# Rescheduling of row loads, hidden-row transposes, deviation stores and layernorm statistics across the sync, Vector and GpSimd streams

A Trainium2 kernel in raw Bass, reviewed for correctness before it was run.

## The reference

~~~python
import numpy as np
import jax
import jax.numpy as jnp
def _softmax(x, axis=-1):
    return jax.nn.softmax(x, axis=axis)
def _gelu(x):
    return jax.nn.gelu(x, approximate=True)
def _silu(x):
    return jax.nn.silu(x)
def _sigmoid(x):
    return jax.nn.sigmoid(x)
def _layernorm(x, axis=-1, eps=1e-05):
    m = jnp.mean(x, axis=axis, keepdims=True)
    v = jnp.var(x, axis=axis, keepdims=True)
    return (x - m) / jnp.sqrt(v + eps)
def _scatter_add(tgt, idx, src, axis=0):
    return tgt.at[idx].add(src)
def _segment_sum(src, seg, n):
    return jax.ops.segment_sum(src, seg, n)
kernel_name = 'mk_sandwich_d1_jaxref_r2_2a031b'
def setup_inputs(seed: int=0):
    np.random.seed(seed)
    _w = jnp.asarray
    def _L0_attn_setup():
        import jax, jax.numpy as jnp
        import numpy as np
        NEG = 10000.0
        key = jax.random.key(seed)
        ks = jax.random.split(key, 5)
        B, S, D = (2, 1024, 512)
        std = 1.0 / np.sqrt(D)
        return {'x': jax.random.normal(ks[0], (B, S, D), dtype=jnp.float32), 'Wq': jax.random.normal(ks[1], (D, D), dtype=jnp.float32) * std, 'bq': jnp.zeros((D,), jnp.float32), 'Wk': jax.random.normal(ks[2], (D, D), dtype=jnp.float32) * std, 'bk': jnp.zeros((D,), jnp.float32), 'Wv': jax.random.normal(ks[3], (D, D), dtype=jnp.float32) * std, 'bv': jnp.zeros((D,), jnp.float32), 'Wo': jax.random.normal(ks[4], (D, D), dtype=jnp.float32) * std, 'bo': jnp.zeros((D,), jnp.float32)}
    _L0_attn_in = _L0_attn_setup()
    def _L0_ffn_setup():
        import jax, jax.numpy as jnp
        import numpy as np
        B, L, C1, C2, K, K_IN = (4, 512, 512, 512, 32, 32)
        BN_EPS = 1e-05
        def _gated_bottleneck(x2d, conv_w, conv_b, gamma, beta, lin_w, lin_b):
            n = x2d.shape[0]
            g = conv_w.shape[0]
            xc = jnp.einsum('ngf,gf->ng', x2d.reshape(n, g, 4), conv_w) + conv_b
            mean = jnp.mean(xc, axis=0)
            var = jnp.mean((xc - mean) ** 2, axis=0)
            xn = (xc - mean) * jax.lax.rsqrt(var + BN_EPS) * gamma + beta
            xa = jax.nn.gelu(xn, approximate=False)
            return xa @ lin_w.T + lin_b
        key = jax.random.key(seed)
        ks = jax.random.split(key, 8)
        g = C1 // 4
        w_std = (2.0 / C2) ** 0.5
        lin_std = (1.0 / g) ** 0.5
        return {'x': jax.random.normal(ks[0], (B, L, C1), jnp.float32), 'weight': jax.random.normal(ks[1], (C1, C2), jnp.float32) * w_std, 'bias': jnp.zeros((C2,), jnp.float32), 'so_conv_w': jax.random.normal(ks[2], (g, 4), jnp.float32) * 0.5, 'so_conv_b': jnp.zeros((g,), jnp.float32), 'so_gamma': jnp.ones((g,), jnp.float32), 'so_beta': jnp.zeros((g,), jnp.float32), 'so_lin_w': jax.random.normal(ks[3], (C2, g), jnp.float32) * lin_std, 'so_lin_b': jnp.zeros((C2,), jnp.float32), 'si_conv_w': jax.random.normal(ks[4], (g, 4), jnp.float32) * 0.5, 'si_conv_b': jnp.zeros((g,), jnp.float32), 'si_gamma': jnp.ones((g,), jnp.float32), 'si_beta': jnp.zeros((g,), jnp.float32), 'si_lin_w': jax.random.normal(ks[5], (C1, g), jnp.float32) * lin_std, 'si_lin_b': jnp.zeros((C1,), jnp.float32)}
    _L0_ffn_in = _L0_ffn_setup()
    _d = {'L0_attn_x': _L0_attn_in['x'], 'L0_attn_Wq': _L0_attn_in['Wq'], 'L0_attn_bq': _L0_attn_in['bq'], 'L0_attn_Wk': _L0_attn_in['Wk'], 'L0_attn_bk': _L0_attn_in['bk'], 'L0_attn_Wv': _L0_attn_in['Wv'], 'L0_attn_bv': _L0_attn_in['bv'], 'L0_attn_Wo': _L0_attn_in['Wo'], 'L0_attn_bo': _L0_attn_in['bo'], 'L0_ffn_weight': _L0_ffn_in['weight'], 'L0_ffn_bias': _L0_ffn_in['bias'], 'L0_ffn_so_conv_w': _L0_ffn_in['so_conv_w'], 'L0_ffn_so_conv_b': _L0_ffn_in['so_conv_b'], 'L0_ffn_so_gamma': _L0_ffn_in['so_gamma'], 'L0_ffn_so_beta': _L0_ffn_in['so_beta'], 'L0_ffn_so_lin_w': _L0_ffn_in['so_lin_w'], 'L0_ffn_so_lin_b': _L0_ffn_in['so_lin_b'], 'L0_ffn_si_conv_w': _L0_ffn_in['si_conv_w'], 'L0_ffn_si_conv_b': _L0_ffn_in['si_conv_b'], 'L0_ffn_si_gamma': _L0_ffn_in['si_gamma'], 'L0_ffn_si_beta': _L0_ffn_in['si_beta'], 'L0_ffn_si_lin_w': _L0_ffn_in['si_lin_w'], 'L0_ffn_si_lin_b': _L0_ffn_in['si_lin_b']}
    _x0 = _d['L0_attn_x']
    _d['L0_attn_x'] = jax.random.normal(jax.random.fold_in(jax.random.key(seed), 1), (4, 2048, 512), dtype=_x0.dtype)
    del _x0
    return _d
def reference(L0_attn_x, L0_attn_Wq, L0_attn_bq, L0_attn_Wk, L0_attn_bk, L0_attn_Wv, L0_attn_bv, L0_attn_Wo, L0_attn_bo, L0_ffn_weight, L0_ffn_bias, L0_ffn_so_conv_w, L0_ffn_so_conv_b, L0_ffn_so_gamma, L0_ffn_so_beta, L0_ffn_so_lin_w, L0_ffn_so_lin_b, L0_ffn_si_conv_w, L0_ffn_si_conv_b, L0_ffn_si_gamma, L0_ffn_si_beta, L0_ffn_si_lin_w, L0_ffn_si_lin_b):
    def _L0_attn_ref(x, Wq, bq, Wk, bk, Wv, bv, Wo, bo):
        import jax, jax.numpy as jnp
        import numpy as np
        NEG = 10000.0
        q = jax.nn.relu(x @ Wq + bq)
        k = jax.nn.relu(x @ Wk + bk)
        v = jax.nn.relu(x @ Wv + bv)
        D = q.shape[-1]
        e = jnp.einsum('bqd,bkd->bqk', q, k) / jnp.sqrt(jnp.float32(D))
        S = e.shape[-1]
        causal = (jnp.arange(S)[None, :] > jnp.arange(S)[:, None]).astype(e.dtype)
        e = e - NEG * causal[None, :, :]
        e = jnp.exp(e - jnp.max(e, axis=-1, keepdims=True))
        attn = e / jnp.sum(e, axis=-1, keepdims=True)
        y = jnp.einsum('bqk,bkd->bqd', attn, v)
        return jax.nn.relu(y @ Wo + bo)
    def _L0_ffn_ref(x, weight, bias, so_conv_w, so_conv_b, so_gamma, so_beta, so_lin_w, so_lin_b, si_conv_w, si_conv_b, si_gamma, si_beta, si_lin_w, si_lin_b):
        import jax, jax.numpy as jnp
        import numpy as np
        B, L, C1, C2, K, K_IN = (4, 512, 512, 512, 32, 32)
        BN_EPS = 1e-05
        def _gated_bottleneck(x2d, conv_w, conv_b, gamma, beta, lin_w, lin_b):
            n = x2d.shape[0]
            g = conv_w.shape[0]
            xc = jnp.einsum('ngf,gf->ng', x2d.reshape(n, g, 4), conv_w) + conv_b
            mean = jnp.mean(xc, axis=0)
            var = jnp.mean((xc - mean) ** 2, axis=0)
            xn = (xc - mean) * jax.lax.rsqrt(var + BN_EPS) * gamma + beta
            xa = jax.nn.gelu(xn, approximate=False)
            return xa @ lin_w.T + lin_b
        b, l, c1 = x.shape
        c2 = weight.shape[1]
        x2d = x.reshape(b * l, c1)
        bi = jnp.arange(b)[:, None, None]
        li = jnp.arange(l)[None, :, None]
        score_out = jax.nn.softmax(_gated_bottleneck(x2d, so_conv_w, so_conv_b, so_gamma, so_beta, so_lin_w, so_lin_b).reshape(b, l, c2), axis=-1)
        s_v_out, s_i_out = jax.lax.top_k(score_out, K)
        full = jnp.einsum('blc,co->blo', x, weight)
        out_k = jnp.take_along_axis(full, s_i_out, axis=-1) * s_v_out
        out_branch = jnp.zeros((b, l, c2), x.dtype).at[bi, li, s_i_out].add(out_k)
        score_in = jax.nn.softmax(_gated_bottleneck(x2d, si_conv_w, si_conv_b, si_gamma, si_beta, si_lin_w, si_lin_b).reshape(b, l, c1), axis=-1)
        s_v_in, s_i_in = jax.lax.top_k(score_in, K_IN)
        x_gated = jnp.take_along_axis(x, s_i_in, axis=-1) * s_v_in
        x_sparse = jnp.zeros((b, l, c1), x.dtype).at[bi, li, s_i_in].add(x_gated)
        in_branch = jnp.einsum('blc,co->blo', x_sparse, weight)
        return out_branch + in_branch + bias
    x = L0_attn_x
    x = x + _layernorm(_L0_attn_ref(_layernorm(x, axis=-1), L0_attn_Wq, L0_attn_bq, L0_attn_Wk, L0_attn_bk, L0_attn_Wv, L0_attn_bv, L0_attn_Wo, L0_attn_bo), axis=-1)
    x = x + _layernorm(_L0_ffn_ref(_layernorm(x, axis=-1), L0_ffn_weight, L0_ffn_bias, L0_ffn_so_conv_w, L0_ffn_so_conv_b, L0_ffn_so_gamma, L0_ffn_so_beta, L0_ffn_so_lin_w, L0_ffn_so_lin_b, L0_ffn_si_conv_w, L0_ffn_si_conv_b, L0_ffn_si_gamma, L0_ffn_si_beta, L0_ffn_si_lin_w, L0_ffn_si_lin_b), axis=-1)
    return x
_drawn_inputs = setup_inputs
def setup_inputs(seed=0):
    import zlib
    import numpy as np
    out = dict(_drawn_inputs(seed))
    spreads = {'L0_attn_bq': (0.0, 0.8),
     'L0_attn_bk': (0.0, 0.8),
     'L0_attn_bv': (0.0, 0.1),
     'L0_attn_bo': (0.0, 0.1),
     'L0_ffn_bias': (0.0, 0.1),
     'L0_ffn_so_conv_b': (0.0, 0.8),
     'L0_ffn_so_gamma': (1.0, 0.6),
     'L0_ffn_so_beta': (0.0, 0.8),
     'L0_ffn_so_lin_b': (0.0, 0.8),
     'L0_ffn_si_conv_b': (0.0, 0.8),
     'L0_ffn_si_gamma': (1.0, 0.6),
     'L0_ffn_si_beta': (0.0, 0.8),
     'L0_ffn_si_lin_b': (0.0, 0.8)}
    factors = {'L0_ffn_weight': 3.065,
     'L0_ffn_so_conv_w': 4.731,
     'L0_ffn_so_lin_w': 4.507,
     'L0_ffn_si_conv_w': 4.934,
     'L0_ffn_si_lin_w': 4.665}
    for name, (base, spread) in spreads.items():
        noise = np.random.default_rng([zlib.crc32(name.encode()), seed]).standard_normal(out[name].shape)
        drawn = base * np.exp(spread * noise) if base else spread * noise
        out[name] = jnp.asarray(drawn.astype(out[name].dtype))
    for name, factor in factors.items():
        out[name] = (out[name] * factor).astype(out[name].dtype)
    return out
~~~

## The kernel before

This version passed the check below.

Parts that the change does not touch are left out, as marked.

~~~python
from contextlib import ExitStack
import numpy as np
import concourse.bass as bass
from concourse import mybir
F32 = mybir.dt.float32
F16 = mybir.dt.float16
ALU = mybir.AluOpType
ACT = mybir.ActivationFunctionType
AX = mybir.AxisListType
P = 128
B, S, D = 4, 2048, 512
G = D // 4
C = D // P
TILES = S // P
GROUP = 4
GROUPS = TILES // GROUP
TOPK = 32
EPS = 1e-5
NEG = 10000.0
W_SCALE = 2.0 ** 8
A_SCALE = 2.0 ** 5
P_SCALE = 2.0 ** 13
QKV_DOWN = A_SCALE / (W_SCALE * W_SCALE)
S_SCALE = 1.0 / (A_SCALE * A_SCALE * float(np.sqrt(np.float32(D))))
V_DOWN = 1.0 / W_SCALE
O_GAIN = P_SCALE * A_SCALE
FF_SCALE = W_SCALE * W_SCALE
def chunks_of(t):
    return t // GROUP + 1
NG = B * GROUPS
TS = B * TILES
HALF = 8
HALVES = HALF * (NG + 1) + 5
VQK = ("v", "q", "k")
W_PIECES = ((2, 0, 128), (2, 128, 512), (0, 0, 512), (1, 0, 512), (3, 0, 512))
# ... lines 36 to 41 left out
FIRST = len(VQK) * C
QUARTERS = 7
H_STEPS = 11
# ... lines 45 to 56 left out
def stages(H):
    g, h = divmod(H, HALF)
    kind, c = (VQK + ("vo",))[h // 2], 2 * (h % 2)
    if g >= NG:
        return []
    if g and kind != "vo":
        return [("products", kind, g, h % 2)]
    return [(kind, g, c), (kind, g, c + 1)]
def s_tile(H):
    g, h = divmod(H, HALF)
    if h == 7 and g < NG:
        return GROUP * g
    if h in (0, 2, 4) and 0 < g <= NG:
        return GROUP * (g - 1) + 1 + h // 2
    return None
def pv_tile(H):
    g, h = divmod(H, HALF)
    if h in (1, 3, 5, 6) and 0 < g <= NG:
        return GROUP * (g - 1) + (1, 3, 5, 6).index(h)
    return None
def due(H, lag):
    g, h = divmod(H - lag, HALF)
    if h in (2, 3, 5, 6) and 0 < g <= NG:
        return GROUP * (g - 1) + (2, 3, 5, 6).index(h)
    return None
def opening(g):
    return 0 < g <= NG and GROUP * (g - 1) % TILES == 0
def pe_items(H):
    attention = []
    if s_tile(H) is not None:
        attention = [("s", s_tile(H), j) for j in range(chunks(s_tile(H)))]
    if pv_tile(H) is not None:
        attention = [("pv", pv_tile(H), j) for j in range(chunks(pv_tile(H)))]
    items = stages(H) + attention if H % HALF < 2 else attention + stages(H)
    if opening(H // HALF) and H % HALF == 6:
        items = stages(H)[:1] + attention + stages(H)[1:]
    if due(H, 4) == 0:
# ... lines 94 to 103 left out
def layer_block(nc, x, wqkvo, bqkv, bo, ffw, ffb, linw, linb, convw, chan, ident, negid, mask, out):
    ctx = ExitStack()
    with ctx:
        def sem(name):
            return ctx.enter_context(nc.semaphore(name))
        def sig(name, step=1):
            return Count(sem(name), step)
        x1_d = nc.dram_tensor("x1_scratch", [TS, P, D], F32, kind="Internal").ap()
        h2_d = nc.dram_tensor("h2_scratch", [TS, P, D], F32, kind="Internal").ap()
        wc_d = nc.dram_tensor("wc_scratch", [len(VQK), P, QUARTERS, 1024], F16, kind="Internal").ap()
        xc_d = nc.dram_tensor("xc_scratch", [TS, P, 2 * P], F32, kind="Internal").ap()
        x_t = x.rearrange("b (t p) d -> (b t) p d", p=P)
        psum = ctx.enter_context(nc.psum_tensor("psum", [P, 8, 512], F32))
        M_BANK = [psum[:, n, :] for n in range(6)]
        Y_BANK = [psum[:, n, :] for n in (6, 7)]
        def keep(name, shape, dt):
            return ctx.enter_context(nc.sbuf_tensor(name, shape, dt))
# ... lines 121 to 127 left out
        with ExitStack() as actx:
            def sa(name, shape, dt):
                return actx.enter_context(nc.sbuf_tensor(name, shape, dt))
# ... lines 131 to 169 left out
        with ExitStack() as bctx:
            def sc(name, shape, dt):
                return bctx.enter_context(nc.sbuf_tensor(name, shape, dt))
# ... lines 173 to 226 left out
        A_BANK, C_BANK, B_BANK = M_BANK[0:3]
        P_BANKS = (A_BANK, C_BANK, B_BANK, A_BANK, C_BANK, A_BANK, B_BANK)
# ... lines 229 to 290 left out
        OWN = TS - GROUP
        SHORT = TS - 2
# ... lines 293 to 330 left out
        LAG_IN, LAG_STAT, LAG_NORM, LAG_OUT = 2, 3, 4, 5
        TOP_STEPS = 2 * (2 * (TOPK // 8) - 1)
# ... lines 333 to 371 left out
        LAST = TS - 1
# ... lines 373 to 378 left out
        L_BANK = [psum[:, n, :] for n in (0, 1)]
        HT_BANK, XT_BANK = psum[:, 2, :], psum[:, 3, :]
        F_BANK, I_BANK = psum[:, 4, :], psum[:, 5, :]
        X_BANKS = psum[:, 6:8, :].rearrange("p b (t r n) -> p (b t) r n", t=2, r=2)
        S_BANK = psum[:, 5, :]
        ct_ps = sig("ct_ps")
        OUT, IN = 0, 1
        PREP = HALF * NG
        def gelu_at(n):
            return n // GROUP + 1
        def live(i, lag):
            return 0 <= i - lag < TS
        with nc.Block() as block:
            @block.sync
            def _(sp):
                def load_x(g, j):
                    if g == 1:
                        sp.wait_ge(rows_ps.sem, rows_ps.at(j))
                    elif g > 1:
                        sp.wait_ge(h_lo.sem, h_lo.at(H_STEPS * (g - 1) - 1))
                    sp.dma_start(xg[:, j, :], x_t[GROUP * g + j]).then_inc(xg_in[j].sem, 16)
                def transpose_h(g, *qs):
                    for q in qs:
                        if q < 4 and g > 2:
                            sp.wait_ge(vqk_ps.sem, vqk_ps.at(product_at("k", g - 2, q)))
                        if q >= 4 and g > 1:
                            sp.wait_ge(vqk_ps.sem, vqk_ps.at(product_at("k", g - 1, q)))
                        sp.wait_ge(h_lo.sem, h_lo.at(H_STEPS * (g - 1) + (0, 3, 1, 6, 8, 9, 10)[q]))
                        for a in range(2):
                            dst = hT_early[:, g % 2, q, a] if q < 4 else hT_late[:, q - 4, a]
                            sp.dma_start_transpose(dst.rearrange("p c (t n) -> p (c t) n", t=2), hhl[:, q % 4, a, :]) \
                                .then_inc(hT_in[(0, 0, 1, 1, 2, 2, 3)[q]].sem, 16)
                def store_mixed(kind):
                    n = VQK.index(kind)
                    w = "qkv".index(kind)
                    sp.wait_ge(w_lo_ok.sem, w_lo_ok.at(5 + n))
                    for p, whole, j, i in ((0, w_first[:, :, w], 0, 0), (2, w_first[:, :, w], 1, 0), (6, w_first[:, :, w], 1, 1),
                                           (1, mixed[kind], 1, 1), (3, mixed[kind], 0, 0), (4, mixed[kind], 1, 0),
                                           (5, mixed[kind], 0, 1)):
                        for a in range(2):
                            sp.dma_start(wc_d[n, :, p, 512 * a:512 * (a + 1)].rearrange("p (c n) -> p c n", c=2),
                                         whole[:, a, 2 * j:2 * j + 2, 256 * i:256 * (i + 1)]).then_inc(wc_out, 16)
                def first_ring():
                    sp.wait_ge(wc_out, 32 * QUARTERS * len(VQK))
                    for n, (a, b) in enumerate(((0, 2), (2, 4), (4, 6), (6, 7))):
                        sp.dma_start(ring[:, a:b].rearrange("p q a c n -> p q (a c n)"), wc_d[0, :, a:b, :]).then_inc(w_in[n], 16)
                def transpose_p(T):
                    for j in range(chunks(T)):
                        n, w = chunk_at(T, j), width(T, j)
                        need(sp, pv_ps, n - 4)
                        sp.wait_ge(p_lo.sem, p_lo.at(n))
                        for a in range(2):
                            sp.dma_start_transpose(pT[:, n % 4, a, 0:w].rearrange("p (c n) -> p c n", n=P), phl[:, n % 4, a, 0:w]) \
                                .then_inc(pT_in[n % 4].sem, 16)
                def load_residual(T):
                    need(sp, x1_out[T % 4], T // 4 - 1)
                    need(sp, h2_ok, T - 4)
                    sp.dma_start(xr[:, T % 4, :], x_t[T]).then_inc(xr_in[T % 4].sem, 16)
                def store_x1(T):
                    sp.wait_ge(x1_ok.sem, x1_ok.at(T))
                    sp.dma_start(x1_d[T], xr[:, T % 4, :]).then_inc(x1_out[T % 4].sem, 16)
                def store_x1_last(T):
                    sp.wait_ge(n_ok.sem, n_ok.at(T))
                    sp.dma_start(x1_d[T], ob[:, T % 2, :]).then_inc(x1_out[T % 4].sem, 16)
                def store_h2(T):
                    sp.wait_ge(h2_ok.sem, h2_ok.at(T))
                    sp.dma_start(h2_d[T], hb[:, T % 2, :]).then_inc(h2_out[T % 2].sem, 16)
                def store_xc(T):
                    signal, i = deviation_of(T)
                    sp.wait_ge(signal.sem, signal.at(i))
                    sp.dma_start(xc_d[T], dev_of(T)[:, 0, :]).then_inc(xc_out[T % 2].sem, 16)
                def rows_of(H):
                    for lag, move in ((-1, load_residual), (2, store_x1), (4, store_h2), (6, store_xc)):
                        if due(H, lag) is not None:
                            move(due(H, lag))
                def load_conv(k):
                    need(sp, ct_ps, k - 2)
                    for n in range(2):
                        sp.wait_ge(xc_out[n].sem, xc_out[n].at((GROUP * k + 2 + n) // 2))
                    sp.dma_start(xcg[:, k % 2].rearrange("p t r n -> p t (r n)"),
                                 xc_d[GROUP * k:GROUP * (k + 1)].rearrange("t p n -> p t n")).then_inc(xc_in[k % 2].sem, 16)
                def load_h2(n):
                    need(sp, xs_ok, n - 4)
                    need(sp, hT_ps, n - 4)
                    sp.wait_ge(h2_out[n % 2].sem, h2_out[n % 2].at(n // 2))
                    sp.dma_start(h2[:, n % 4, :], h2_d[n]).then_inc(h2_in[n % 4].sem, 16)
                def load_x1(n):
                    need(sp, out_ok, n - 8)
                    sp.wait_ge(x1_out[n % 4].sem, x1_out[n % 4].at(n // 4))
                    sp.dma_start(x1[:, n % 8, :], x1_d[n]).then_inc(x1_in[n % 8].sem, 16)
                def store(n):
                    sp.wait_ge(out_ok.sem, out_ok.at(n))
                    sp.dma_start(out[n], zn_of(n)).then_inc(out_st[n % 2].sem, 16)
                def store_last(n, at):
                    sp.wait_ge(out_last.sem, out_last.at(at))
                    sp.dma_start(out[n], zn_of(n)).then_inc(out_st[n % 2].sem, 16)
                def load_w(n):
                    w, a, b = W_PIECES[n]
                    sp.dma_start(w_stage[:, w, :, a:b], wqkvo[w].rearrange("(c p) n -> p c n", p=P)[:, :, a:b]).then_inc(w_in[n], 16)
                load_x(0, 0)
                load_x(0, 1)
                sp.dma_start(idn[:], ident).then_inc(ident_in, 16)
                load_x(0, 2)
                load_x(0, 3)
                load_w(0)
                load_w(1)
                sp.dma_start(bqkv_s[:], bqkv).then_inc(bias_in, 16)
                load_w(2)
                load_w(3)
                for j in range(GROUP):
                    load_x(1, j)
                sp.dma_start(mask_s[:], mask).then_inc(const_in, 16)
                load_w(4)
                sp.dma_start(bo_b[:], bo).then_inc(const_in, 16)
                sp.dma_start(chan_s[:], chan).then_inc(const_in, 16)
                sp.dma_start(cw_b[:], convw).then_inc(const_in, 16)
                for H in range(PREP + 4):
                    g, h = divmod(H, HALF)
                    if h == 3 and pv_tile(H) is not None:
                        transpose_p(GROUP * (g - 1) + 2)
                    if h == 5 and pv_tile(H) is not None:
                        transpose_p(GROUP * (g - 1) + 3)
                    if h == 5 and g + 1 < NG:
                        transpose_h(g + 1, 1)
                    rows_of(H)
                    if h == 1 and pv_tile(H) is not None:
                        transpose_p(GROUP * (g - 1) + 1)
                    if H in (1, 3, 5):
                        store_mixed(VQK[H // 2])
                    if H == 6:
                        first_ring()
                    if h == 4 and g + 1 < NG:
                        transpose_h(g + 1, 0, 2)
                    if h == 6 and g + 1 < NG:
                        transpose_h(g + 1, 3, 4, 5)
                    if h == 7 and g < NG:
                        transpose_p(GROUP * g)
                    if h == 7 and g + 1 < NG:
                        transpose_h(g + 1, 6)
                    if h == 7 and g + 2 < NG:
                        for j in range(GROUP):
                            load_x(g + 2, j)
                    if H == PREP:
                        sp.wait_ge(vo_lo.sem, vo_lo.at(TS - 1))
                        for dst, src in ((lw[:], linw), (lb_raw[:], linb), (nid[:], negid)):
                            sp.dma_start(dst, src).then_inc(lin_in, 16)
                        sp.dma_start(wstage[:], ffw.rearrange("(c p) n -> p c n", p=P)).then_inc(ffw_in, 16)
                        sp.dma_start(ffb_b[:], ffb).then_inc(ffw_in, 16)
                load_residual(TS - 2)
                store_x1(TS - 4)
                store_xc(TS - 5)
                load_residual(TS - 1)
                store_h2(TS - 4)
                store_xc(TS - 4)
                store_x1(TS - 3)
                transpose_p(TS - 1)
                store_h2(TS - 3)
                store_xc(TS - 3)
                for k in range(2):
                    load_conv(k)
                for n in range(3):
                    load_h2(n)
                    load_x1(n)
                store_x1_last(TS - 2)
                store_xc(TS - 2)
                store_x1_last(TS - 1)
                store_h2(TS - 2)
                store_xc(TS - 1)
                store_h2(TS - 1)
                for i in range(TS):
                    if live(i, -2) and i >= 1:
                        load_h2(i + 2)
                    if i % GROUP == 2 and i // GROUP + 2 < TS // GROUP:
                        load_conv(i // GROUP + 2)
                    if i >= 3:
                        load_x1(i)
                    if live(i, LAG_OUT):
                        store(i - LAG_OUT)
                store(LAST - 4)
                store_last(LAST - 1, 0)
                store_last(LAST, 1)
                store(LAST - 3)
                store_last(LAST - 2, 2)
                for s in out_st:
                    sp.wait_ge(s.sem, s.at(TS // 2 - 1))
            @block.tensor
            def _(pe):
                def three(outp, n, total, stat, mov):
                    for k, (a, c) in enumerate(((0, 0), (0, 1), (1, 0))):
                        mm = nc.tensor.matmul(outp, stat(a), mov(c), start=(n == 0 and k == 0),
                                              stop=(n == total - 1 and k == 2))
                    return mm
                def take_m(item):
                    n = m_place[item]
# ... lines 573 to 818 left out
            def _(act):
# ... lines 820 to 878 left out
                def refill(kind, g, n):
                    run = run_of(kind, g) + 1
                    if run < len(VQK) * (NG - 1):
                        a, b = ((0, 2), (2, 4), (4, 6), (6, 7))[n]
                        nc.scalar.dma_start(ring[:, a:b].rearrange("p q a c n -> p q (a c n)"), wc_d[run % len(VQK), :, a:b, :]) \
                            .then_inc(w_in[n], 16)
                def hi_vo(g, j):
                    T = GROUP * g + j
# ... lines 887 to 921 left out
                for H in range(PREP + 4):
                    g, h = divmod(H, HALF)
                    s, st = s_tile(H), stages(H)
                    kind = VQK[h // 2] if h < 6 and 0 < g < NG else None
                    if g == 0 and h < 6:
                        for i in st:
# ... lines 928 to 980 left out
                    if H in (1, 2, 4):
                        mixed_hi(VQK[H // 2])
                    if due(H, 0) is not None:
                        relu_o(due(H, 0))
                    if due(H, 1) is not None:
                        normed(due(H, 1))
                    if 3 <= h < 7 and g + 1 < NG:
                        hi_h(g + 1, *((0, 2), (1,), (3,), (4, 5, 6))[h - 3])
                    if due(H, 4) == 0:
# ... lines 990 to 1125 left out
            def _(dve):
# ... lines 1127 to 1136 left out
                def lo_rows(j):
                    dve.wait_ge(rows_hi.sem, rows_hi.at(j))
                    cols = slice(P * j, P * (j + 1))
                    nc.vector.tensor_tensor(hT_first[:, 1, :, cols], Y_BANK[j % 2].rearrange("p (c n) -> p c n", c=C),
                                            hT_first[:, 0, :, cols], ALU.subtract).then_inc(rows_lo.sem, 1)
                def ln_stats(g, j):
                    dve.wait_ge(xg_in[j].sem, xg_in[j].at(g))
                    nc.vector.bn_stats(st1[:, j, :], xg[:, j, :]).then_inc(ln_stat.sem, 1)
# ... lines 1145 to 1160 left out
                def sum_11(kind, g):
                    sum_quarter(kind, g, 2, 0, COPY_1)
                def sum_12(kind, g):
                    sum_quarter(kind, g, 4, 1, COPY_U2)
                def sum_22(kind, g):
                    sum_quarter(kind, g, 5, 3, COPY_U3)
                def sum_21(kind, g):
# ... lines 1168 to 1180 left out
                def lo_vo(g, j):
                    T = GROUP * g + j
# ... lines 1183 to 1221 left out
                def bias_o(T):
# ... lines 1223 to 1227 left out
                    nc.vector.scalar_tensor_tensor(ob[:, T % 2, :], Y_BANK[T % 2], rcp[:, T % 2:T % 2 + 1], bo_b[:], ALU.mult, ALU.add) \
                        .then_inc(o_ev.sem, 1)
                def attention_stats(T):
                    dve.wait_ge(relu_ok.sem, relu_ok.at(T))
                    nc.vector.bn_stats(st2[:], ob[:, T % 2, :]).then_inc(st2_ok.sem, 1)
                    wait_apart(dve, st2_ok, st2_ok.at(T))
                    nc.vector.bn_aggr(mv2[:, T % 2, :], st2[:]).then_inc(mv2_ok.sem, 1)
                def residual_stats(T):
                    dve.wait_ge(x1_ok.sem, x1_ok.at(T))
                    nc.vector.bn_stats(st3[:], xr[:, T % 4, :]).then_inc(st3_ok.sem, 1)
# ... lines 1238 to 1245 left out
                def side(T, r):
# ... lines 1247 to 1252 left out
                    nc.vector.tensor_reduce(dsq[:, T % 2, 0, P * r:P * (r + 1)], prod[:].rearrange("p (g f) -> p g f", f=4),
                                            AX.X, ALU.add).then_inc(xc_ok.sem, 1)
                def convolution(T):
                    second_rows(T)
                    for r in range(2):
# ... lines 1258 to 1295 left out
                def deviations(T):
                    dve.wait_ge(xc_ok.sem, xc_ok.at(2 * T + 1))
                    nc.vector.tensor_tensor(dev_of(T)[:, 0, :], dev_of(T)[:, 0, :], pilot[:], ALU.subtract).then_inc(dev_last.sem, 1)
                    squares(T)
                def late(H, *steps):
                    for lag, step in steps:
                        if due(H, lag) is not None:
                            step(due(H, lag))
                ln_stats(0, 0)
                ln_stats(0, 1)
                ln_norm(0, 0)
                ln_stats(0, 2)
                ln_norm(0, 1)
                ln_stats(0, 3)
                ln_norm(0, 2)
                lo_rows(0)
# ... lines 1312 to 1316 left out
                weight_lo(1)
                weight_lo(2)
                first, rest_of = slice(0, 2), slice(2, 4)
                for H in range(PREP + 4):
                    g, h = divmod(H, HALF)
                    s, st = s_tile(H), stages(H)
                    kind = VQK[h // 2] if h < 6 and 0 < g < NG else None
                    if g == 0 and h < 6:
                        for i in st:
                            lo_vqk(*i)
                    elif h == 0:
                        if kind:
                            sum_11(kind, g)
                        late(H, (2, residual_stats))
                        if kind:
                            lo_11(kind, g)
                        score_rows(s)
                        late(H, (3, convolution))
                    elif h == 1:
                        early = s_tile(H - 1)
                        if kind:
                            sum_12(kind, g)
                            sum_22(kind, g)
                        lo_p(early, first)
                        if kind:
                            lo_12(kind, g)
                            sum_21(kind, g)
                        lo_p(early, rest_of)
                        if kind:
                            lo_22(kind, g)
                            lo_21(kind, g)
                        late(H, (3, convolution))
                    elif h == 2:
                        score_rows(s)
                        if kind:
                            sum_11(kind, g)
                        late(H, (0, bias_o))
                        lo_p(s, first)
                        if kind:
                            lo_11(kind, g)
                        lo_p(s, rest_of)
                    elif h == 4:
                        score_rows(s)
                        if kind:
                            sum_11(kind, g)
                        late(H, (1, attention_stats))
                        lo_p(s, first)
                        if kind:
                            lo_11(kind, g)
                        lo_p(s, rest_of)
                        late(H, (2, residual_stats))
                    elif h in (3, 5):
                        late(H, (3, convolution), (1, attention_stats), (2, residual_stats))
                        if kind:
                            sum_12(kind, g)
                            sum_22(kind, g)
                            lo_12(kind, g)
                        late(H, (0, bias_o))
                        if kind:
                            sum_21(kind, g)
                            lo_22(kind, g)
                            lo_21(kind, g)
                    elif h == 7:
                        if g == 0:
                            dve.wait_ge(wc_out, 32 * QUARTERS * len(VQK))
                        score_rows(s)
                        lo_vo(*st[0][1:])
                        late(H, (1, attention_stats))
                        lo_p(s, first)
                        lo_vo(*st[1][1:])
                        lo_p(s, rest_of)
                        late(H, (2, residual_stats))
                    elif h == 6:
                        late(H, (3, convolution), (1, attention_stats), (2, residual_stats))
                        lo_vo(*st[0][1:])
                        late(H, (0, bias_o))
                        lo_vo(*st[1][1:])
                    if H == 0:
                        weight_lo(3)
                    if H == 1:
                        weight_lo(4)
                    if H in (1, 2, 4):
                        mixed_lo(VQK[H // 2])
                    if g + 1 < NG:
                        if h == 0:
                            ln_stats(g + 1, 0)
                            ln_stats(g + 1, 1)
                        if h == 1:
                            ln_stats(g + 1, 2)
                            ln_stats(g + 1, 3)
                        if h == 2:
                            for j in range(GROUP):
                                ln_norm(g + 1, j)
                    if H == 4:
                        dve.wait_ge(const_in, 16 * 4)
                        nc.vector.tensor_scalar(bo_b[:], bo_b[:], O_GAIN, None, ALU.mult).then_inc(setup_bo, 1)
                        dve.wait_ge(setup_bo, 1)
                        dve.wait_ge(ident_in, 16)
                    if H == PREP + 3:
                        nc.vector.memset(ones[:], -1.0 / W_SCALE)
                        dve.wait_ge(lb_ok, 2)
                        nc.vector.scalar_tensor_tensor(lb[:], lb_hi[:], idn[0:2, 1:2], lb_raw[:], ALU.mult, ALU.subtract) \
                            .then_inc(lin_lo, 1)
                T = TS - 1
                attention_stats(T - 2)
                score_chunk(T, 0)
                residual_stats(T - 3)
                score_chunk(T, 1)
                second_rows(T - 3)
                products(T - 3)
                score_chunk(T, 2)
                groups(T - 3)
                score_chunk(T, 3)
                score_max(T)
                deviations(T - 3)
                residual_stats(T - 2)
                weight_in_lo(0)
                lo_p(T, first)
                lo_p(T, rest_of)
                second_rows(T - 2)
                products(T - 2)
                groups(T - 2)
                bias_o(T - 1)
                deviations(T - 2)
                attention_stats(T - 1)
                weight_in_lo(1)
                weight_in_lo(2)
                residual_in(T - 1)
                shifted_stats(T - 1)
                unscaled_products(T - 1)
                groups(T - 1)
                bias_o(T)
                scaled_deviations(T - 1)
                attention_stats(T)
                second_rows(T - 1)
                residual_in(T)
                shifted_stats(T)
                unscaled_products(T)
                groups(T)
                scaled_deviations(T)
                second_rows(T)
                for n, op in enumerate((
# ... lines 1459 to 1577 left out
            def _(pool):
# ... lines 1579 to 1595 left out
                def difference(g, step, dst, a, b):
                    if step == 2:
                        pool.wait_ge(hn_ok.sem, hn_ok.at(GROUP * g + GROUP - 1))
                    pool.wait_ge(h_lo.sem, h_lo.at(H_STEPS * (g - 1) + step - 1))
                    tiles = [xg[:, 2 * t:2 * t + 2, 256 * j:256 * (j + 1)] for j, t in (dst, a, b)]
                    nc.gpsimd.tensor_tensor(*tiles, ALU.subtract).then_inc(h_lo.sem, 1)
                def mix(kind):
                    n, w = VQK.index(kind), "qkv".index(kind)
                    pool.wait_ge(w_lo_ok.sem, w_lo_ok.at({"v": 1, "q": 2, "k": 3}[kind]))
                    a11, a12, a21, a22 = [w_stage[:, w, 2 * j:2 * j + 2, 256 * i:256 * (i + 1)] for i, j in ((0, 0), (0, 1), (1, 0), (1, 1))]
                    nc.gpsimd.tensor_tensor(a22, a21, a22, ALU.add).then_inc(mix_ok, 1)
                    pool.wait_ge(mix_ok, 4 * n + 1)
                    nc.gpsimd.tensor_tensor(a21, a11, a21, ALU.subtract).then_inc(mix_ok, 1)
                    pool.wait_ge(mix_ok, 4 * n + 2)
                    nc.gpsimd.tensor_tensor(a11, a22, a11, ALU.subtract).then_inc(mix_ok, 1)
                    pool.wait_ge(mix_ok, 4 * n + 3)
                    nc.gpsimd.tensor_tensor(a12, a12, a11, ALU.subtract).then_inc(mix_ok, 1)
                def attention_scale(T):
                    m = mv2[:, T % 2, :]
                    wait_apart(pool, mv2_ok, mv2_ok.at(T))
                    nc.gpsimd.tensor_scalar(ve2[:], m[:, 1:2], EPS * O_GAIN * O_GAIN, None, ALU.add).then_inc(ve2_ok.sem, 1)
                    pool.wait_ge(ve2_ok.sem, ve2_ok.at(T))
                    nc.gpsimd.tensor_tensor(rs2[:, T % 2, 0:1], ve2[:], expo[:, 0:1], ALU.pow).then_inc(rsd2_ok.sem, 1)
                    wait_apart(pool, rsd2_ok, rsd2_ok.at(T))
                    nc.gpsimd.tensor_scalar(rs2[:, T % 2, 1:2], m[:, 0:1], rs2[:, T % 2, 0:1], -1.0, ALU.mult, ALU.mult) \
                        .then_inc(rs2_ok.sem, 1)
                def residual(T):
                    pool.wait_ge(n_ok.sem, n_ok.at(T))
                    pool.wait_ge(xr_in[T % 4].sem, xr_in[T % 4].at(T // 4))
                    nc.gpsimd.tensor_tensor(xr[:, T % 4, :], ob[:, T % 2, :], xr[:, T % 4, :], ALU.add).then_inc(x1_ok.sem, 1)
                def second_scale(T):
                    wait_apart(pool, mv3_ok, mv3_ok.at(T))
                    nc.gpsimd.tensor_scalar(ve3[:], mv3[:, T % 2, 1:2], EPS, None, ALU.add).then_inc(ve3_ok.sem, 1)
                    pool.wait_ge(ve3_ok.sem, ve3_ok.at(T))
                    nc.gpsimd.tensor_tensor(rs3[:, T % 2, :], ve3[:], expo[:, 0:1], ALU.pow).then_inc(rs3_ok.sem, 1)
                def channel_sum(T):
                    pool.wait_ge(x_ev.sem, x_ev.at(0))
                    wait_apart(pool, xc_ok, xc_ok.at(2 * T + 1))
                    nc.gpsimd.tensor_tensor(dsq[:, T % 2, 0, :], dsq[:, T % 2, 0, :], pilot[:], ALU.subtract).then_inc(dev_ok.sem, 1)
                    pool.wait_ge(dev_ok.sem, dev_ok.at(T))
                    nc.gpsimd.tensor_tensor(dsq[:, T % 2, 1, :], dsq[:, T % 2, 0, :], dsq[:, T % 2, 0, :], ALU.mult) \
                        .then_inc(dsq_ok.sem, 1)
                    pool.wait_ge(dsq_ok.sem, dsq_ok.at(T))
                    need(pool, csum_ok, T - 1)
                    nc.gpsimd.tensor_tensor(csum[:], csum[:], dsq[:, T % 2], ALU.add).then_inc(csum_ok.sem, 1)
                pool.wait_ge(setup_pool, 6)
                for j in range(GROUP):
                    ln_scale(0, j, 1)
                pool.wait_ge(bias_in, 16)
                nc.gpsimd.tensor_scalar(bqkv_s[:], bqkv_s[:], A_SCALE, None, ALU.mult).then_inc(setup_bias, 1)
                for H in range(PREP + 4):
                    g, h = divmod(H, HALF)
                    if h == 1 and g + 1 < NG:
                        ln_scale(g + 1, 0, GROUP)
                    if due(H, 1) is not None:
                        attention_scale(due(H, 1))
                    if due(H, 2) is not None:
                        second_scale(due(H, 2))
                    if due(H, 1) is not None:
                        residual(due(H, 1))
                    if due(H, 4) is not None and due(H, 4) < OWN:
                        channel_sum(due(H, 4))
                    if H in (0, 1, 3):
                        mix(VQK[(H + 1) // 2])
                    if h == 3 and g + 1 < NG:
                        lo_h(g + 1, 0)
                        lo_h(g + 1, 2)
                        difference(g + 1, 2, (0, 0), (0, 1), (0, 0))
                    if h == 4 and g + 1 < NG:
                        lo_h(g + 1, 1)
                        difference(g + 1, 4, (0, 1), (1, 1), (0, 1))
                        difference(g + 1, 5, (0, 0), (1, 1), (0, 0))
                    if h == 5 and g + 1 < NG:
                        lo_h(g + 1, 3)
                        difference(g + 1, 7, (1, 0), (0, 0), (1, 0))
                    if h == 6 and g + 1 < NG:
                        for q in (4, 5, 6):
                            lo_h(g + 1, q)
                attention_scale(TS - 3)
                second_scale(TS - 4)
                residual(TS - 3)
                second_scale(TS - 3)
                attention_scale(TS - 2)
                second_scale(TS - 2)
                attention_scale(TS - 1)
                second_scale(TS - 1)
                pool.wait_ge(const_in, 16 * 4)
                pool.wait_ge(bn_stat, 1)
                nc.gpsimd.tensor_tensor(bn_mean[:], bn_dev[:], chan_s[:, :, 0], ALU.add).then_inc(bn_off, 1)
                pool.wait_ge(bn_off, 1)
                nc.gpsimd.tensor_tensor(bn_mean[:], bn_mean[:], chan_s[:, :, 0], ALU.subtract).then_inc(bn_off, 1)
                pool.wait_ge(bn_off, 2)
                pool.wait_ge(bn_stat, 4)
                nc.gpsimd.tensor_tensor(bn_ve[:], bn_ve[:], expo[:, 0:2], ALU.pow).then_inc(bn_ok_b, 1)
                pool.wait_ge(fw_lo, C)
                def select(k, s):
                    if s == IN:
                        pool.wait_ge(top_ok.sem, top_ok.at(TOP_STEPS * (k + 1) - 1))
                        need(pool, xs_ok, k - 2)
                    else:
                        need(pool, t1_ok, k - 2)
                    nc.gpsimd.tensor_tensor(sel[:, k % 2, s, :], ex[:, k % 4, s, :], rest[:, k % 2, s, :], ALU.subtract) \
                        .then_inc(sel_ok.sem, 1)
                def gate_in(k):
                    pool.wait_ge(sel_ok.sem, sel_ok.at(2 * k))
# ... lines 1701 to 1776 left out
OUT_ROWS = B * TILES
def kernel(**inputs):
# ... lines 1779 to 1804 left out
    aps = [nc.dram_tensor(n, v.shape, mybir.dt.from_np(v.dtype), kind="ExternalInput").ap() for n, v in arrays.items()]
    out = nc.dram_tensor("out", [OUT_ROWS, P, D], F32, kind="ExternalOutput").ap()
# ... lines 1807 to 1810 left out
~~~

## The change

The change retimes work between half-steps of the group pipeline without changing any arithmetic. Deviation rows go to DRAM one half-step earlier, the next group's x rows are loaded at the start of the group that normalises them, and the late transposes move to the last half-step. The layernorm statistics and scale follow the later load. In groups that open a batch, where attention is short, the Vector engine takes the product sums before the delayed row work so that TensorE's banks free sooner.

~~~diff
--- before.py
+++ after.py
@@ -447,9 +447,9 @@
                     signal, i = deviation_of(T)
                     sp.wait_ge(signal.sem, signal.at(i))
                     sp.dma_start(xc_d[T], dev_of(T)[:, 0, :]).then_inc(xc_out[T % 2].sem, 16)
                 def rows_of(H):
-                    for lag, move in ((-1, load_residual), (2, store_x1), (4, store_h2), (6, store_xc)):
+                    for lag, move in ((-1, load_residual), (2, store_x1), (4, store_h2), (5, store_xc)):
                         if due(H, lag) is not None:
                             move(due(H, lag))
                 def load_conv(k):
                     need(sp, ct_ps, k - 2)
@@ -497,28 +497,28 @@
                     if h == 3 and pv_tile(H) is not None:
                         transpose_p(GROUP * (g - 1) + 2)
                     if h == 5 and pv_tile(H) is not None:
                         transpose_p(GROUP * (g - 1) + 3)
-                    if h == 5 and g + 1 < NG:
-                        transpose_h(g + 1, 1)
                     rows_of(H)
                     if h == 1 and pv_tile(H) is not None:
                         transpose_p(GROUP * (g - 1) + 1)
                     if H in (1, 3, 5):
                         store_mixed(VQK[H // 2])
                     if H == 6:
                         first_ring()
+                    if h == 0 and 0 < g and g + 1 < NG:
+                        for j in range(GROUP):
+                            load_x(g + 1, j)
                     if h == 4 and g + 1 < NG:
                         transpose_h(g + 1, 0, 2)
+                    if h == 5 and g + 1 < NG:
+                        transpose_h(g + 1, 1)
                     if h == 6 and g + 1 < NG:
-                        transpose_h(g + 1, 3, 4, 5)
+                        transpose_h(g + 1, 3)
                     if h == 7 and g < NG:
                         transpose_p(GROUP * g)
                     if h == 7 and g + 1 < NG:
-                        transpose_h(g + 1, 6)
-                    if h == 7 and g + 2 < NG:
-                        for j in range(GROUP):
-                            load_x(g + 2, j)
+                        transpose_h(g + 1, 4, 5, 6)
                     if H == PREP:
                         sp.wait_ge(vo_lo.sem, vo_lo.at(TS - 1))
                         for dst, src in ((lw[:], linw), (lb_raw[:], linb), (nid[:], negid)):
                             sp.dma_start(dst, src).then_inc(lin_in, 16)
@@ -1365,12 +1365,16 @@
                             lo_11(kind, g)
                         lo_p(s, rest_of)
                         late(H, (2, residual_stats))
                     elif h in (3, 5):
-                        late(H, (3, convolution), (1, attention_stats), (2, residual_stats))
-                        if kind:
+                        if kind and opening(g):
                             sum_12(kind, g)
                             sum_22(kind, g)
+                        late(H, (3, convolution), (1, attention_stats), (2, residual_stats))
+                        if kind and not opening(g):
+                            sum_12(kind, g)
+                            sum_22(kind, g)
+                        if kind:
                             lo_12(kind, g)
                         late(H, (0, bias_o))
                         if kind:
                             sum_21(kind, g)
@@ -1397,14 +1401,11 @@
                         weight_lo(4)
                     if H in (1, 2, 4):
                         mixed_lo(VQK[H // 2])
                     if g + 1 < NG:
-                        if h == 0:
-                            ln_stats(g + 1, 0)
-                            ln_stats(g + 1, 1)
                         if h == 1:
-                            ln_stats(g + 1, 2)
-                            ln_stats(g + 1, 3)
+                            for j in range(GROUP):
+                                ln_stats(g + 1, j)
                         if h == 2:
                             for j in range(GROUP):
                                 ln_norm(g + 1, j)
                     if H == 4:
@@ -1644,9 +1645,9 @@
                 pool.wait_ge(bias_in, 16)
                 nc.gpsimd.tensor_scalar(bqkv_s[:], bqkv_s[:], A_SCALE, None, ALU.mult).then_inc(setup_bias, 1)
                 for H in range(PREP + 4):
                     g, h = divmod(H, HALF)
-                    if h == 1 and g + 1 < NG:
+                    if h == 2 and g + 1 < NG:
                         ln_scale(g + 1, 0, GROUP)
                     if due(H, 1) is not None:
                         attention_scale(due(H, 1))
                     if due(H, 2) is not None:
~~~

## The check

The check is the build for the chip, then a run in the instruction-level simulator with its race detector on. The run must end, and the outputs must be finite and agree with the reference within bounds. The ways it can end:

A. it passes
B. a data race: two accesses to the same memory (SBUF, PSUM or DRAM) that nothing orders, a PSUM bank conflict among them
C. a semaphore race: a wait that different increments can meet, or an increment or clear that is not ordered with a wait and can change what the wait sees
D. deadlock or hang: instructions wait on each other for ever, whether the build finds the cycle, the simulator stops, or the run times out
E. NaN or inf turns up in an output or on the way
F. wrong values: finite, but they differ from the reference by more than the check allows
G. a read of memory that was never written or still holds another tile's data, or an access out of bounds
H. the build refuses the kernel: no space, an operand or instruction that the hardware rules do not allow, or a check of the builder such as low-precision accumulation
I. the chip stops the program with an error

## The review, before the run

Sizes used below: B=4, TILES=16, so TS=64, NG=16, PREP=128. The H loops of the sync, Vector and GpSimd streams run H = 0..131.

**x loads.** The old code loaded g+2 at h 7 for g = 0..13. The new code loads g+1 at h 0 for g = 1..14. Both cover groups 2..15 once, and group 1 stays in the prologue. `load_x(g+1)` waits for the last `h_lo` step of group g, which GpSimd finishes at h 6 of group g-1. `ln_stats` at h 1 follows the load, `ln_scale` on GpSimd at h 2 follows that, and `ln_norm` comes at the end of Vector's h 2. No cycle, and the `ln_stat` order over j is unchanged.

**Transposes.** The issue order was 0,2 | 1 | 3,4,5 | 6 and is now 0,2 | 1 | 3 | 4,5,6. The sequence on `hT_in` is the same. Quarters 4 and 5 now sit behind `transpose_p(GROUP * g)`, which needs TensorE's products up to h 6 and Vector's h 7. The products that use them start at h 1 of the next group. Moving quarter 1 behind `rows_of` at h 5 puts it behind `store_x1`, whose `x1_ok` comes from GpSimd at h 4. Safe.

**Vector reorder for `opening(g)`.** `sum_12` and `sum_22` move ahead of `attention_stats` (h 3), or of `convolution` and `residual_stats` (h 5). They need that step's products and copies. In the old order these already had to arrive before `bias_o`, hence before ScalarE's `relu_o` and `normed`. No cycle found; the hidden ScalarE lines leave a little doubt.

**`store_xc` at lag 5, steady state.** `channel_sum` runs at lag 4 on GpSimd and signals `dev_ok`, so the data exists one half-step before the store. It comes from `convolution` at lag 3. Ordered by `signal.at(i)`.

**`store_xc` at the end of the loop: least trusted.** The loop's last step is H=131.
- With lag 6, H-6 = 125 = 15·8+5, so the last loop store was T = 4·14+2 = 58. The tail then starts with `store_xc(TS - 5)` = 59, an exact join.
- With lag 5, H-5 = 126 = 15·8+6, so `due` returns T = 4·14+3 = 59 inside the loop.
- The tail is unchanged and still issues `store_xc(TS - 5)`, so tile 59 is stored twice.
- The other lags join cleanly: `load_residual` ends at 61, and `store_x1` and `store_h2` both end at 59.

Consequences of the second store:
- Both DMAs write `xc_d[59]`. Between them the sync stream waits only for `load_residual(TS-2)` and `store_x1(TS-4)`, neither of which waits for the first store's `xc_out[1]`. The Trainium skill's DMA page says that two DMAs on one queue are not ordered by the queue. This is an unordered write pair in DRAM.
- After the first copy `xc_out[1]` holds 16·30 = 480, the value that frees tile 59's deviation buffer. If tile 61 reuses that `dsq` slot, Vector may write it while the second DMA still reads it.
- The second copy takes the count to 496, the value meant for tile 61. Tile 61 then gives 512, which is `xc_out[1].at(31)`, so the wait of `load_conv(15)` on `xc_out[1]` no longer shows by itself that tile 63 is stored. That wait alone would not order its read of `xc_d[63]` after that write.
- Two DMAs in flight also share one semaphore, so the count 480 can be reached by a mix of both. The same skill page, on why a DMA increments by 16, warns of this.

The copies write the same bytes and the late loads are far away in time, so the numbers would probably still be right. Extra increments only satisfy waits earlier, so no hang follows. The race detector is what should object, most likely on memory around `xc_d[59]` or the deviation buffer, otherwise on the semaphore.

**Space, shapes, numerics.** No allocation, operand or dtype changes.

Chances: A 9%, B 62%, C 20%, D 5%, E 0.5%, F 1.5%, G 1%, H 0.5%, I 0.5%.

Forecast: B

## The result

The version failed with a data race.

~~~text
RaceCondition: Single-core race (core 0)
WRITE(xc_scratch) without proper synchronization with prior op WRITE(xc_scratch) that updates xc_out1 to 480, but this WRITE only waited on xc_out1 >= 464. Both are SDMA packets (numbered per (queue, engine) ring, over the whole run, in the order their producers registered them): prior is packets on HWDGE queue of SP (qSPDynamicHW) engines 0,1,2,3,4,5,6,7,8,9,10,11,12,13,14,15 (#889 on engine 0); current is packets on HWDGE queue of SP (qSPDynamicHW) engines 0,1,2,3,4,5,6,7,8,9,10,11,12,13,14,15 (#892 on engine 0): same ring (engine 0), but no packet from #889 up to (not including) #892 carrie [cut]
Prior Instruction I-1809 :  SP DMACopy wait:S[dev_ok]>=60 out=[dt.float32@xc_scratch_set+1933312:[[256, 128], [1, 256]]] in=[dt.float32@dsq_set+512:[[1024, 128], [1, 256]]] queue=qSPDynamicHW mode=Copy oob_is_err=True cce_op=AluOpType.bypass single_packet=False ant_dge_precooked=True  update:S[xc_out1]+=16
Current Instruction I-1816 :  SP DMACopy wait:S[dev_ok]>=60 out=[dt.float32@xc_scratch_set+1933312:[[256, 128], [1, 256]]] in=[dt.float32@dsq_set+512:[[1024, 128], [1, 256]]] queue=qSPDynamicHW mode=Copy oob_is_err=True cce_op=AluOpType.bypass single_packet=False ant_dge_precooked=True  update:S[xc_out1]+=16
~~~

## The repair

A later version passed the same check. Against the failing version:

~~~diff
--- before.py
+++ after.py
@@ -520,19 +520,18 @@
                         transpose_h(g + 1, 4, 5, 6)
                     if H == PREP:
                         sp.wait_ge(vo_lo.sem, vo_lo.at(TS - 1))
                         for dst, src in ((lw[:], linw), (lb_raw[:], linb), (nid[:], negid)):
                             sp.dma_start(dst, src).then_inc(lin_in, 16)
                         sp.dma_start(wstage[:], ffw.rearrange("(c p) n -> p c n", p=P)).then_inc(ffw_in, 16)
                         sp.dma_start(ffb_b[:], ffb).then_inc(ffw_in, 16)
                 load_residual(TS - 2)
                 store_x1(TS - 4)
-                store_xc(TS - 5)
                 load_residual(TS - 1)
                 store_h2(TS - 4)
                 store_xc(TS - 4)
                 store_x1(TS - 3)
                 transpose_p(TS - 1)
                 store_h2(TS - 3)
                 store_xc(TS - 3)
                 for k in range(2):
                     load_conv(k)
~~~

## Why

The change altered one lag in `rows_of`, from `(6, store_xc)` to `(5, store_xc)`, and left the code after the loop as it was. Loop and tail together must store each tile's deviations once. After the change they store tile 59 twice.

**Where the loop stops.** PREP = 8·16 = 128, so the loop `for H in range(PREP + 4)` ends at H = 131. `due(H, lag)` splits H − lag by 8 and returns a tile for remainders 2, 3, 5 and 6.
- Lag 6: 131 − 6 = 125 = 15·8 + 5, tile 4·14 + 2 = 58. The tail began with `store_xc(TS - 5)`, tile 59, so the two met exactly.
- Lag 5: 131 − 5 = 126 = 15·8 + 6, tile 4·14 + 3 = 59. The tail still began with tile 59.

**How the message follows.**
- Each tile in `xc_d` is 128·256 = 32768 elements, and the offset 1933312 in both instructions is 59·32768.
- Both read `dsq_set+512`, slot 1, and both carry `wait:S[dev_ok]>=60`, the signal of tile 59.
- At H = 131 the other three moves of `rows_of` return no tile, so `store_xc(59)` is the last DMA of the loop. Then come `load_residual(TS - 2)`, `store_x1(TS - 4)` and `store_xc(TS - 5)`. The second store is three DMAs after the first, which fits packets #889 and #892 on one ring.
- Odd tiles 1 to 59 are 30 stores, so the first copy of tile 59 raises `xc_out1` to 16·30 = 480. The second copy should have waited for 480. The tool knows only of 464 = 16·29, the store of tile 57.
- The two DMAs between wait on `x1_out`, `h2_ok` and `x1_ok`, none of which orders the first copy's write.

Two writes to the same DRAM bytes with nothing that orders them is the race reported.

The duplicate also spoils the counts. From tile 59 on, `xc_out[1]` runs one store ahead: 528 at the end instead of 512. `load_conv(15)` waits for `xc_out[1].at(31)`, which is 512. With the extra 16 the count can reach that value before the store of tile 63 lands, so this wait by itself no longer shows that store. The tool stopped at the earlier conflict, so these later consequences were not run.

**The repair.** It deletes the tail's `store_xc(TS - 5)` and nothing else. The loop now ends at tile 59 and the tail starts at `store_xc(TS - 4)`, tile 60. Each tile is written once, and odd tiles again total 32·16 = 512. This is a cure and does not merely silence the check. A wait on `xc_out` between the copies would have ordered the two writes, but the count would still run one ahead.

Everything else in the change stays in the version that passed: the moved `load_x`, the reordered `transpose_h` calls, the `opening(g)` branch on Vector, and the later `ln_stats` and `ln_scale`. They have nothing to do with this failure. The lag of 5 itself also stays; only its pairing with the old tail was wrong.

The evidence does not show which line supplied the wait for 464. `store_xc` waits only on the deviation signal, so the value probably came through the chain behind `dev_ok`, in lines left out above. It also does not show whether the failing version's outputs would have been right.

## On a chip

As long as slot 1 of `dsq` is not rewritten before the second copy has read it, the two writes carry the same bytes to the same place, and by themselves they would most likely do no harm. The surplus increment means that the wait of `load_conv(15)` on `xc_out[1]` no longer shows by itself that the store of tile 63 has landed, and the Trainium skill's DMA page says that DMAs on one queue do not order each other's data. This rests on the count in the code and on that page; nothing shown was run on a chip.

## The review in hindsight

The review named the fault and the letter. The step that decided it was to evaluate `due` at the last trip, H = 131, for the old and the new lag, and to lay the result beside the first tile of the tail: 58 then 59 before, 59 then 59 after. It did the same for `load_residual`, `store_x1` and `store_h2`, found that they join cleanly, and so isolated one line.

It then looked for an order between the two copies, saw that the two DMAs between them never wait on `xc_out[1]`, and put `xc_d[59]` first among the likely places. The figure 480 in its text is the one in the tool's message. Its readings that the same bytes would be written, which made wrong values unlikely, and that extra increments only satisfy waits earlier, which ruled out a hang from them, agree with what the tool stopped on.

Its other concerns, the `dsq` slot and the weakened wait of `load_conv(15)`, were not reached by the run. The clearance of the transpose work and, with a little doubt, of the reordered Vector work is borne out by the repaired version, which keeps all of it and passes.

## What to carry to other kernels

When a lag or offset in a software-pipelined loop changes, recompute the last tile the loop handles and compare it with the first tile of the hand-written tail; do the same where the loop starts. An overlap of one tile gives a second write, unordered unless something waits for the first, and, where each store raises a counting semaphore, one surplus increment, which can let later waits on that semaphore pass a step early. Do not count on both DMAs being on one queue: the DMA page of the Trainium skill says that the ordering a kernel author has is the completion semaphore, and that sharing a queue is no substitute for waiting on it.
